# A change to a kernel

A Trainium2 kernel in raw Bass. Each change is traced through the code before it is run; then its result is given, and at the end why.

## The inputs

From the reference program:

~~~python
kernel_name = 'mk_gnn_preln_d2_gnn_r32_10fe89'
~~~

The reference program's inputs, by name, type and shape:

~~~text
x: float32 [50000, 128]
src: int32 [50000]
dst: int32 [50000]
edge_attr_64: float32 [50000, 64]
L0_gnn_Wq: float32 [128, 128]
L0_gnn_bq: float32 [128]
L0_gnn_Wk: float32 [128, 128]
L0_gnn_bk: float32 [128]
L0_gnn_Wv: float32 [128, 128]
L0_gnn_bv: float32 [128]
L0_gnn_Wskip: float32 [128, 128]
L0_gnn_bskip: float32 [128]
L1_gnn_W_kernel: float32 [128, 256]
L1_gnn_W_bias: float32 [256]
L1_gnn_We_kernel: float32 [64, 128]
L1_gnn_We_bias: float32 [128]
~~~

## The kernel

This version passes the check below. Parts that the changes do not touch are left out, as marked.

~~~python
from contextlib import ExitStack
import numpy as np
import concourse.bass as bass
from concourse import mybir
from concourse.alu_op_type import AluOpType as ALU
F32 = mybir.dt.float32
BF16 = mybir.dt.bfloat16
I32 = mybir.dt.int32
ACT = mybir.ActivationFunctionType
AX_X = mybir.AxisListType.X
N, D, E, HEADS, DE = 50000, 128, 50000, 4, 64
CH = D // HEADS
NODES = 100
TILES = N // NODES
# ... lines 15 to 23 left out
ROWS = 125
# ... lines 25 to 43 left out
    def plus(self, n):
        return Batch(self.off + n, self.i)
# ... lines 46 to 55 left out
def wait(eng, sem, value):
    if isinstance(value, int) and value <= 0:
        return
    eng.wait_ge(sem, value)
# ... lines 60 to 63 left out
def steps(eng, body, first, last):
# ... lines 65 to 68 left out
    with eng.Fori(0, rounds) as i:
# ... lines 70 to 73 left out
def build(nc, x, edges, ea, Wq, bq, Wk, bk, Wv, bv, Ws, bs, W1, b1, We, be, out):
    x1 = nc.dram_tensor("x1_rows", (N, D), F32, kind="Internal").ap()
    starts_dram = nc.dram_tensor("window_starts", (2 * TG, ROWS), I32, kind="Internal").ap()
    with ExitStack() as ctx:
# ... lines 78 to 117 left out
        unsorted = sb("unsorted", [1, 3])
# ... lines 119 to 124 left out
        chunk_hi = sb("chunk_hi", [1, TILES])
# ... lines 126 to 184 left out
        ps_dv, ps_misc, ps_agg, ps_mT = banks[4], banks[5], banks[6], banks[7]
        ps_pair = [ps_agg, ps_mT]
# ... lines 187 to 200 left out
        list_step = sem("list_step")
        falls_summed = sem("falls_summed")
        long_done = [sem("L0_long_done"), sem("L1_long_done")]
        class Layer:
            def __init__(self, n):
                def s(name):
                    return sem(f"L{n}_{name}")
                self.win = [s("win_loaded0"), s("win_loaded1")]
                self.xn = [[s("nodes_loaded0"), s("nodes_loaded1")], [s("last_nodes_loaded0"), s("last_nodes_loaded1")]]
                self.ea = [s("edge_feat_loaded0"), s("edge_feat_loaded1")]
                self.gat = [s("gathered0"), s("gathered1")]
                self.stored = [s("stored0"), s("stored1")]
                self.idx = s("idx_step")
                self.turned_idx = s("idx_turned")
                self.pair_free = s("pair_free")
                self.cols = s("gather_cols_ready")
                self.small_turn = s("small_turn_starts")
                self.member = s("member_built")
                self.bn = s("bn_stats_done")
                self.stat = s("stat_step")
                self.seg = s("segment_step")
                self.spread = s("rows_spread")
                self.shift = s("shift_ready")
                self.relu = s("relu_done")
                self.hT = s("h_turned")
                self.hT_sb = s("h_turned_copied")
                self.mT = s("member_turned")
                self.mT_sb = s("member_turned_copied")
                self.qkv = s("qkv_ready")
                self.qkv_sb = s("qkv_copied")
                self.dv = s("skip_and_qe_ready")
                self.tile = s("tile_step")
                self.aT = s("alpha_turned")
                self.maxT = s("max_turned")
                self.mid = s("mid_step")
                self.exp = s("exp_done")
                self.agg = s("agg_ready")
                self.fin = s("fin_step")
                self.added = s("skip_added")
        class LongTiles:
            def __init__(self, n):
                def s(name):
                    return sem(f"L{n}_long_{name}")
                self.n = n
                self.rows = s("rows_loaded")
                self.edges = s("edges_loaded")
                self.feat = s("features_loaded")
                self.gathered = s("gathered")
                self.stored = s("stored")
                self.go = s("waits_over")
                self.dve_tile, self.act_tile, self.pe_tile = s("dve_tile"), s("act_tile"), s("pe_tile")
                self.dve, self.act, self.pe = s("dve_chunk"), s("act_chunk"), s("pe_chunk")
                self.first = {
                    "SP": [],
                    "Pool": [],
                    "DVE": [(self.dve_tile, T_DVE[n]), (self.dve, C_DVE[n])],
                    "Activation": [(self.act_tile, T_ACT[n]), (self.act, C_ACT[n])],
                    "PE": [(self.pe_tile, T_PE[n]), (self.pe, C_PE[n])],
                }
        L0, L1 = Layer(0), Layer(1)
        S0, S1 = LongTiles(0), LongTiles(1)
        block = ctx.enter_context(nc.Block())
        dst_rows = edges.rearrange("(r c) two -> r (c two)", c=ROWS)
        def long_tiles(eng, L, S, before, chunk, after):
            for p in range(2):
                eng.wait_ge(L.stored[p], 16 * (BATCHES // 2))
            eng.wait_ge(list_step, 12)
            count = eng.value_load(long_count[0:1, 0:1], min_val=0, max_val=TILES)
            cursor = eng.alloc_register(f"L{S.n}_cursor_{eng.engine.name}")
            chunks = eng.alloc_register(f"L{S.n}_chunks_{eng.engine.name}")
            eng.reg_mov(cursor, 0)
            eng.reg_mov(chunks, 1)
            for primed, by in S.first[eng.engine.name]:
                eng.sem_inc(primed, by)
            with eng.If(count > 0):
                with eng.Fori(1, count + 1) as i:
                    tile = eng.value_load(next_long[0:1, bass.ds(eng.snap(cursor), 1)], min_val=0, max_val=TILES - 1)
                    first = eng.value_load(first_chunk[0:1, bass.ds(tile, 1)], min_val=0, max_val=EROWS - 1)
                    end = eng.value_load(end_chunk[0:1, bass.ds(tile, 1)], min_val=1, max_val=EROWS)
                    if before:
                        before(i, tile, eng.snap(chunks))
                    with eng.Fori(first, end) as c:
                        if chunk:
                            chunk(c, tile, eng.snap(chunks))
                        eng.reg_add(chunks, chunks, 1)
                    if after:
                        after(i, tile, eng.snap(chunks))
                    eng.reg_mov(cursor, tile + 1)
        @block.sync
        def _(sp):
            for j, w in enumerate((Wq, Wk, Wv, Ws)):
                sp.dma_start(w0[:, j, :], w).then_inc(const_load, 16)
            sp.dma_start(w1[:], W1).then_inc(const_load, 16)
            sp.wait_ge(zeroed, 1)
            sp.dma_start(weaug[0:DE, 0:D], We).then_inc(const_load, 16)
            for j, b in enumerate((bq, bk, bv, bs)):
                sp.dma_start(brow[:, j, :], b.rearrange("(o n) -> o n", o=1)).then_inc(const_load, 16)
            sp.dma_start(brow[:, 4:6, :].rearrange("o j n -> o (j n)"),
                         b1.rearrange("(o n) -> o n", o=1)).then_inc(const_load, 16)
            sp.dma_start(berow[:], be.rearrange("(o n) -> o n", o=1)).then_inc(const_load, 16)
            with nc.allow_non_contiguous_dma(reason="400 words, once"):
                sp.dma_start(heads_i[:], edges.rearrange("(r c) two -> r c two", c=ROWS)[:, 0, 1:2]
                             .rearrange("r o -> o r")).then_inc(heads_load, 16)
            sp.dma_start(all_e[:], edges.rearrange("(r c) two -> r (c two)", c=EROWS)).then_inc(all_edges_load, 16)
            sp.wait_ge(list_step, 1)
            with nc.allow_non_contiguous_dma(reason="a word a partition, once"):
                sp.dma_start(next_e[0:ROWS - 1, :], edges.rearrange("(r c) two -> r c two", c=EROWS)[1:ROWS, 0, 1:2]
                             ).then_inc(all_edges_load, 16)
            sp.wait_ge(search, 9)
            sp.dma_start(starts_dram, st_i[:]).then_inc(starts_out, 16)
            sp.wait_ge(starts_out, 16)
            sp.dma_start(starts[0:1, 0:2 * TILES], starts_dram.rearrange("(o g) r -> o (g r)", o=1)
                         ).then_inc(starts_in, 16)
            sp.wait_ge(bias_step, 7)
            sp.dma_start(bsplit[0:3, :], bpart[0:1, :, :]).then_inc(bias_placed, 16)
            sp.dma_start(weaug[DE:DE + 1, :], bmsg[:]).then_inc(bias_placed, 16)
            sp.wait_ge(starts_in, 16)
            def batch_starts(k):
                _, found = nc.values_load_multi_w_load_instructions(
                    starts[0:1, bass.ds(k.count(B, 0), B)], engines=(sp.engine,), min_val=0, max_val=E - WIN,
                    skip_runtime_bounds_check_because="counts of edges, held to E - WIN where they were made")
                return found
            def windows(k):
                p = k.par
                wait(sp, L0.idx, k.plus(-2).count(N_IDX, 2))
                sp.wait_ge(starts_in, 16)
                for t, start in enumerate(batch_starts(k)):
                    sp.dma_start(rows_i[t:t + 1, p, :],
                                 edges[bass.ds(start, WIN), :].rearrange("(o e) two -> o (e two)", o=1)
                                 ).then_inc(L0.win[p], 16)
            def features(k):
# ... lines 332 to 401 left out
        def _(pool):
# ... lines 403 to 439 left out
            def add_skip(k):
# ... lines 441 to 443 left out
                pool.tensor_tensor(xo[:, p, :, :], xo[:, p, :, :], xsk[:, p, :, :], ALU.add).then_inc(L0.added, 1)
# ... lines 445 to 458 left out
            steps(pool, lambda k: gathers(L1, k, x1), 0, BATCHES - 1)
            long_tiles(pool, L1, S1, None, long_gather(S1, x1), None)
        @block.vector
        def _(dve):
            dve.memset(next_e[:], E).then_inc(list_step, 1)
            dve.memset(weaug[:], 0.0).then_inc(zeroed, 1)
            dve.memset(bsplit[:], 0.0).then_inc(zeroed, 1)
            dve.memset(ones_b[:], 1.0).then_inc(zeroed, 1)
            dve.memset(w1m[:], 0.0).then_inc(zeroed, 1)
            dve.memset(bmsg[:], 0.0).then_inc(zeroed, 1)
            dve.memset(st[:], 0.0).then_inc(zeroed, 1)
            dve.memset(hT[:], 0.0).then_inc(zeroed, 1)
            dve.memset(alpha[:], 0.0).then_inc(zeroed, 1)
            dve.memset(segm[:, :, 0:WIN + 1:WIN], -BIG).then_inc(zeroed, 1)
            dve.memset(eaw[:], 0.0).then_inc(zeroed, 1)
            dve.wait_ge(zeroed, 10)
            dve.memset(eaw[:, :, :, DE:DE + 1], 1.0).then_inc(zeroed, 1)
            dve.wait_ge(heads_load, 16)
            dve.tensor_copy(heads_f[:], heads_i[:]).then_inc(search, 1)
            dve.wait_ge(heads_spread, 1)
            dve.wait_ge(const_made, 10)
            for g in range(TG):
                ins = dve.tensor_scalar(cmp1[:, g, :], ps_misc[0:ROWS, 0:EROWS], thr[:, g:g + 1], None, ALU.is_lt)
            ins.then_inc(search, 1)
            dve.wait_ge(search, 2)
            dve.tensor_reduce(cnt1[:], cmp1[:], AX_X, ALU.add).then_inc(search, 1)
            dve.wait_ge(search, 3)
            dve.tensor_scalar(row_f[:], cnt1[:], -1.0, 0.0, ALU.add, ALU.max)
            dve.tensor_scalar(row_i[:], cnt1[:], -1.0, 0.0, ALU.add, ALU.max).then_inc(search, 1)
            dve.wait_ge(rows_gather, 16 * TG)
            for g in range(TG):
                ins = dve.tensor_scalar(cmp2[:, g, :], row_e[:, g, 1::2], thr[:, g:g + 1], None, ALU.is_lt)
            ins.then_inc(search, 1)
            dve.wait_ge(search, 5)
            dve.tensor_reduce(cnt2[:], cmp2[:], AX_X, ALU.add).then_inc(search, 1)
            dve.wait_ge(search, 6)
            dve.scalar_tensor_tensor(lo_f[:], row_f[:], float(ROWS), cnt2[:], ALU.mult, ALU.add).then_inc(search, 1)
            dve.wait_ge(search, 7)
            dve.tensor_scalar(st_f[:, 0:TG], lo_f[:], float(E - WIN), None, ALU.min)
            dve.tensor_copy(st_f[:, TG:2 * TG], lo_f[:]).then_inc(search, 1)
            dve.wait_ge(starts_turned, 1)
            dve.tensor_copy(st_i[:], ps_misc[0:2 * TG, 0:ROWS]).then_inc(search, 1)
            dve.wait_ge(all_edges_load, 32)
            dve.tensor_tensor(falls[:, 0:EROWS - 1], all_e[:, 3::2], all_e[:, 1:2 * EROWS - 1:2], ALU.is_lt)
            dve.tensor_tensor(falls[:, EROWS - 1:EROWS], next_e[:], all_e[:, 2 * EROWS - 1:2 * EROWS], ALU.is_lt
                              ).then_inc(list_step, 1)
            dve.wait_ge(list_step, 2)
            dve.tensor_reduce(falls_any[:], falls[:], AX_X, ALU.max).then_inc(list_step, 1)
            dve.memset(zeros[:], 0.0)
            dve.memset(starts[0:1, 2 * TILES:2 * TILES + 1], E)
            dve.wait_ge(const_load, 16 * 12)
            flat = brow[:].rearrange("o j n -> o (j n)")[:, 0:5 * D]
            dve.tensor_copy(bpart[:, 0, :], flat).then_inc(bias_step, 1)
            dve.wait_ge(bias_step, 1)
            dve.tensor_tensor(bres[:, 0, :], flat, bpart[:, 0, :], ALU.subtract).then_inc(bias_step, 1)
            dve.wait_ge(bias_step, 2)
            dve.tensor_copy(bpart[:, 1, :], bres[:, 0, :]).then_inc(bias_step, 1)
            dve.wait_ge(bias_step, 3)
            dve.tensor_tensor(bres[:, 1, :], bres[:, 0, :], bpart[:, 1, :], ALU.subtract).then_inc(bias_step, 1)
            dve.wait_ge(bias_step, 4)
            dve.tensor_copy(bpart[:, 2, :], bres[:, 1, :]).then_inc(bias_step, 1)
# ... lines 520 to 525 stand in the diff
                dve.wait_ge(starts_in, 16)
# ... lines 527 to 534 stand in the diff
                dve.tensor_scalar(is_long, run_len, float(WIN), unsorted[:, 0:1], ALU.is_gt, ALU.max
                                  ).then_inc(list_step, 1)
                dve.wait_ge(list_step, 5)
                dve.tensor_scalar(first_chunk[:], chunk_lo[:], 0.0, unsorted[:, 1:2], ALU.max, ALU.mult)
                dve.tensor_scalar(end_chunk[:], chunk_hi[:], unsorted[:, 2:3], float(EROWS), ALU.max, ALU.min
                                  ).then_inc(list_step, 1)
                dve.tensor_reduce(long_count_f[:], is_long, AX_X, ALU.add).then_inc(list_step, 1)
                dve.tensor_scalar(later, is_long, -NEVER, NEVER, ALU.mult, ALU.add).then_inc(list_step, 1)
                dve.wait_ge(list_step, 8)
                dve.tensor_copy(long_count[:], long_count_f[:]).then_inc(list_step, 1)
                dve.tensor_tensor(later, later, tile_no[:], ALU.add).then_inc(list_step, 1)
                dve.wait_ge(list_step, 10)
                dve.tensor_tensor_scan(later_min[:, ::-1], zeros[:, ::-1], later[:, ::-1], 2 * NEVER,
                                       ALU.add, ALU.min).then_inc(list_step, 1)
                dve.wait_ge(list_step, 11)
                dve.tensor_scalar(next_long[:], later_min[:], float(TILES - 1), None, ALU.min).then_inc(list_step, 1)
            def idx_rows(k):
                p = k.par
                dve.wait_ge(L0.win[p], k.half(16 * B, 16 * B))
                wait(dve, L0.turned_idx, k.plus(-2).count(1, 1))
                wait(dve, L0.spread, k.plus(-2).count(1, 1))
                pairs = rows_i[:, p, :].rearrange("b (e two) -> b e two", two=2)
                dve.tensor_copy(rows_f[:, p, 0, :], pairs[:, :, 0]).then_inc(L0.idx, 1)
                dve.tensor_scalar(rows_f[:, p, 1, :], pairs[:, :, 1], n0tab[:, bass.ds(k.count(1, 0), 1)], None,
                                  ALU.subtract).then_inc(L0.idx, 1)
            def idx_cols(k):
                dve.wait_ge(L0.turned_idx, k.count(1, 1))
                cols = bass.ds(k.count(B, 0), B)
                dve.tensor_copy(src_all[:, cols], ps_misc[:, 0:B]).then_inc(L0.idx, 1)
                dve.tensor_copy(drel_all[:, cols], ps_misc[:, B:2 * B]).then_inc(L0.idx, 1)
            def gather_cols(L, k):
                dve.wait_ge(L0.idx, k.count(N_IDX, 3))
                wait(dve, L.gat[k.par], k.half(16 * B, 0))
                dve.tensor_scalar(src_idx[:, k.par, :], src_all[:, bass.ds(k.count(B, 0), B)], 0, None, ALU.add
                                  ).then_inc(L.cols, 1)
            def segment_mask(k):
                p = k.par
                dve.wait_ge(L0.spread, k.count(1, 1))
                wait(dve, L0.seg, k.plus(-1).count(N_SEG, N_SEG))
                dve.tensor_copy(drep[:], ps_misc[0:BH, 0:WIN]).then_inc(L0.seg, 1)
                dve.wait_ge(L0.seg, k.count(N_SEG, 1))
                dve.tensor_tensor(dne[:], drep[:, 1:WIN], drep[:, 0:WIN - 1], ALU.not_equal).then_inc(L0.seg, 1)
                dve.wait_ge(L0.seg, k.count(N_SEG, 2))
                dve.tensor_scalar(segm[:, p, 1:WIN], dne[:], -BIG, None, ALU.mult).then_inc(L0.seg, 1)
            def members(L, k, first, last, used):
                p, tiles = k.par, last - first
                dve.wait_ge(L0.idx, k.count(N_IDX, 4))
                wait(dve, L.agg, used)
                dve.tensor_tensor(member[:, p, first:last, :],
                                  drel_all[:, bass.ds(k.count(B, first), tiles)].unsqueeze(2)
                                  .to_broadcast([128, tiles, NODES]),
                                  iota[:].unsqueeze(1).to_broadcast([128, tiles, NODES]), ALU.is_equal
                                  ).then_inc(L.member, 1)
            def source_stats(L, k, first=0, last=B):
                p = k.par
                if first == 0:
                    dve.wait_ge(L.gat[p], k.half(16 * B, 16 * B))
                    wait(dve, L.stat, k.plus(-2).count(N_STAT, 1))
                for t in range(first, last):
                    ins = dve.bn_stats(st[:, p, B + t, :], xs[:, p, t, :])
                if last == B:
                    ins.then_inc(L.bn, 1)
            def node_stats(L, k, part):
                p = k.par
                first, last = ((0, 2 * FIRST), (2 * FIRST, B))[part]
                dve.wait_ge(L.xn[part][p], k.half(16, 16))
                if part == 0:
                    wait(dve, L.stat, k.plus(-2).count(N_STAT, 1))
                for t in range(first, last):
                    ins = dve.bn_stats(st[0:NODES, p, t, :], xn[:, p, t, :])
                if part == 1:
                    ins.then_inc(L.bn, 1)
            def stat_math(n, p, c):
                if n == 0:
                    dve.tensor_tensor(ssum[:, c], st[:, p, c, 1], st[:, p, c, 4], ALU.add)
                    dve.tensor_tensor(sdif[:, c], st[:, p, c, 1], st[:, p, c, 4], ALU.subtract)
                    return dve.tensor_tensor(svar[:, c], st[:, p, c, 2], st[:, p, c, 5], ALU.add)
                if n == 1:
                    dve.scalar_tensor_tensor(sd2[:, c], sdif[:, c], 0.25, sdif[:, c], ALU.mult, ALU.mult)
                    return dve.tensor_scalar(sv2[:, c], svar[:, c], 1.0 / D, EPS, ALU.mult, ALU.add)
                if n == 2:
                    return dve.tensor_tensor(var[:, c], sd2[:, c], sv2[:, c], ALU.add)
                if n == 3:
                    return dve.tensor_scalar(guess[:, 0, c], var[:, c].bitcast(I32), -0.5, RSQRT_BITS,
                                             ALU.mult, ALU.add)
                if n == N_STAT:
                    return dve.scalar_tensor_tensor(shift[:, p, c], ssum[:, c], -0.5, rstd[:, p, c],
                                                    ALU.mult, ALU.mult)
                m = (n - 4) // 3
                y = guess[:, m % 2, c].bitcast(F32)
                if (n - 4) % 3 == 0:
                    return dve.tensor_tensor(nwt[:, 0, c], y, y, ALU.mult)
                if (n - 4) % 3 == 1:
                    return dve.scalar_tensor_tensor(nwt[:, 1, c], nwt[:, 0, c], -0.5, var[:, c], ALU.mult, ALU.mult)
                better = guess[:, (m + 1) % 2, c].bitcast(F32) if m < NEWTON - 1 else rstd[:, p, c]
                return dve.scalar_tensor_tensor(better, nwt[:, 1, c], 1.5, y, ALU.add, ALU.mult)
# ... lines 631 to 645 left out
            def segment_max(k):
# ... lines 647 to 649 left out
                dve.tensor_tensor_scan(fmax[:], segm[:, p, 0:WIN], ps_misc[0:BH, 0:WIN], -BIG, ALU.add, ALU.max
                                       ).then_inc(L0.mid, 1)
                dve.wait_ge(L0.mid, k.count(N_MID, 1))
                dve.tensor_tensor_scan(smax[:, ::-1], segm[:, p, 1:WIN + 1][:, ::-1], fmax[:, ::-1], -BIG,
                                       ALU.add, ALU.max).then_inc(L0.mid, 1)
# ... lines 655 to 659 left out
            def weigh(k):
# ... lines 661 to 664 left out
                dve.tensor_tensor(vw[:, p, :, 0:D].rearrange("e t (h c) -> e t h c", **split),
                                  qkv[:, p, :, 2 * D:3 * D].rearrange("e t (h c) -> e t h c", **split),
                                  vw[:, p, :, D:D + HEADS].unsqueeze(3).to_broadcast([128, B, HEADS, CH]),
                                  ALU.mult).then_inc(L0.mid, 1)
            def pair_scores(k, j):
# ... lines 670 to 674 left out
                dve.tensor_tensor(prod[:], ps_dv[:, 2 * D:4 * D].rearrange("e (t c) -> e t c", t=2),
                                  qkv[:, p, t2, D:2 * D], ALU.mult).then_inc(L0.tile, 1)
                if j == 0:
                    wait(dve, L0.added, k.plus(-2).count(1, 1))
                dve.tensor_tensor(xsk[:, p, t2, :], xn[:, p, t2, :],
                                  ps_dv[0:NODES, 0:2 * D].rearrange("e (t c) -> e t c", t=2), ALU.add
# ... lines 681 to 684 left out
                dve.tensor_reduce(alpha[:, p, 2 * HEADS * j:2 * HEADS * (j + 1)],
                                  prod[:].rearrange("e t (h c) -> e (t h) c", h=HEADS), AX_X, ALU.add
                                  ).then_inc(L0.tile, 1)
            def out_step(k, j, n):
# ... lines 689 to 696 left out
                if n == 0:
                    ins = dve.tensor_scalar(den[:, j % 2], a[:, :, D:D + HEADS], 1e-16, None, ALU.add)
                elif n == 1:
                    ins = dve.reciprocal(rden[:, j % 2], den[:, j % 2])
                else:
                    if j == 0:
                        wait(dve, L0.stored[p], k.half(16, 0))
                    ins = dve.tensor_tensor(xo[:, p, t2, :].rearrange("n t (h c) -> n t h c", h=HEADS),
                                            a[:, :, 0:D].rearrange("n t (h c) -> n t h c", h=HEADS),
                                            rden[:, j % 2].unsqueeze(3).to_broadcast([NODES, 2, HEADS, CH]), ALU.mult)
                ins.then_inc(L0.fin, 1)
            def step0(k):
                this, prev, nxt, nxt2, nxt3 = (exists(k.plus(n)) for n in (0, -1, 1, 2, 3))
                def outs(*pairs):
                    for n in range(3):
                        for j in pairs:
                            if prev:
                                out_step(k.plus(-1), j, n)
                def stats(*numbers):
                    for n in numbers:
                        if nxt:
                            stat_step(L0, k.plus(1), n)
                if prev:
                    pair_scores(k.plus(-1), PAIRS - 1)
                if nxt:
                    source_stats(L0, k.plus(1), 5, B)
                    node_stats(L0, k.plus(1), 0)
                if prev:
                    segment_max(k.plus(-1))
                if nxt:
                    node_stats(L0, k.plus(1), 1)
                stats(0)
                if prev:
                    below_max(k.plus(-1))
                stats(1)
                if this:
                    pair_scores(k, 0)
                stats(2, 3, 4, 5)
                if prev:
                    weigh(k.plus(-1))
                stats(6, 7, 8, 9)
                if this:
                    pair_scores(k, 1)
                stats(10, 11)
                outs(0)
                stats(12, 13)
                if nxt:
                    segment_mask(k.plus(1))
                if nxt3:
                    idx_rows(k.plus(3))
                outs(1, 2)
                if this:
                    pair_scores(k, 2)
                if nxt:
                    members(L0, k.plus(1), 0, 6, k.plus(-1).count(PAIRS, 3))
                if nxt3:
                    idx_cols(k.plus(3))
                    gather_cols(L0, k.plus(3))
                outs(3, 4)
                if this:
                    pair_scores(k, 3)
                if nxt:
                    members(L0, k.plus(1), 6, B, k.plus(-1).count(PAIRS, PAIRS))
                if nxt2:
                    source_stats(L0, k.plus(2), 0, 5)
            for n in range(2):
                idx_rows(Batch(n))
                idx_cols(Batch(n))
                gather_cols(L0, Batch(n))
# ... lines 766 to 777 stand in the diff
                t2 = slice(2 * j, 2 * j + 2)
                a = ps_self[q][0:NODES, 0:2 * D].rearrange("n (t c) -> n t c", t=2)
                m = ps_msg[q][0:NODES, 0:2 * (D + 4)].rearrange("n (t c) -> n t c", t=2)
                if n == 0:
                    dve.wait_ge(L1.qkv, k.count(B, 2 * j + 2))
                    wait(dve, L1.tile, k.count(N_OUT, 3 * j))
                    dve.tensor_tensor(yself[:], xn[:, p, t2, :], a, ALU.add).then_inc(L1.tile, 1)
                elif n == 1:
                    dve.tensor_scalar(deg[:], m[:, :, D:D + 1], 1.0, None, ALU.max).then_inc(L1.tile, 1)
                else:
                    dve.wait_ge(L1.tile, k.count(N_OUT, 3 * j + 2))
                    if j == 0:
                        wait(dve, L1.stored[p], k.half(16, 0))
                    for t in range(2):
                        ins = dve.scalar_tensor_tensor(xo[:, p, 2 * j + t, :], m[:, t, 0:D], deg[:, t, :],
                                                       yself[:, t, :], ALU.mult, ALU.add)
                    ins.then_inc(L1.tile, 1)
            def step1(k):
                nxt, nxt2, nxt3 = (exists(k.plus(n)) for n in (1, 2, 3))
                def sums(j, first):
                    for n in range(3):
                        sum_step(k, j, n)
                        if nxt and first is not None:
                            stat_step(L1, k.plus(1), first + n)
                if nxt:
                    node_stats(L1, k.plus(1), 0)
                sums(0, None)
                if nxt:
                    node_stats(L1, k.plus(1), 1)
                    stat_step(L1, k.plus(1), 0)
                sums(1, 1)
                if nxt:
                    for n in range(4, 9):
                        stat_step(L1, k.plus(1), n)
                    for n in range(9, STAT_STEPS):
                        stat_step(L1, k.plus(1), n)
                if nxt3:
                    gather_cols(L1, k.plus(3))
                sums(2, None)
                if nxt:
                    members(L1, k.plus(1), 0, B, k.plus(-1).count(B, B))
                sums(3, None)
                if nxt2:
                    source_stats(L1, k.plus(2), 0, 5)
                sums(4, None)
                if nxt2:
                    source_stats(L1, k.plus(2), 5, B)
            def long_node_stats(S):
                def before(i, tile, n):
                    base = i * T_DVE[S.n]
                    dve.wait_ge(S.rows, i * 16)
                    dve.bn_stats(st[0:NODES, 0, 0, :], xn[:, 0, 0, :]).then_inc(S.dve_tile, 1)
                    for m in range(STAT_STEPS):
                        dve.wait_ge(S.dve_tile, base + (1 + m))
                        stat_math(m, 0, slice(0, 1)).then_inc(S.dve_tile, 1)
                    dve.memset(acc[:], 0.0).then_inc(S.dve_tile, 1)
                    dve.memset(run_max[:], -BIG).then_inc(S.dve_tile, 1)
                    dve.wait_ge(S.pe_tile, i * T_PE[S.n] + 2)
                    if S is S0:
                        ins = dve.tensor_tensor(xsk[:, 0, 0, :], xn[:, 0, 0, :], ps_dv[0:NODES, 0:D], ALU.add)
                    else:
                        ins = dve.tensor_tensor(yself[:, 0, :], xn[:, 0, 0, :], ps_self[0][0:NODES, 0:D], ALU.add)
# ... lines 840 to 856 left out
            def long_chunk0(c, tile, n):
# ... lines 858 to 860 left out
                dve.tensor_scalar(outside[:], member[0:ROWS, 0, 0, :], -1.0, BIG, ALU.add, ALU.mult).then_inc(S.dve, 1)
                long_source_stats(S, n, 3)
                dve.wait_ge(S.act, n * C_ACT[0] + 3)
                dve.tensor_tensor(prod[0:ROWS, 0, :], ps_dv[0:ROWS, 0:D], qkv[0:ROWS, 0, 0, D:2 * D], ALU.mult
                                  ).then_inc(S.dve, 1)
                dve.wait_ge(S.dve, base + 1)
                dve.tensor_reduce(alpha[0:ROWS, 0, 0:HEADS], prod[0:ROWS, 0, :].rearrange("e (h c) -> e h c", h=HEADS),
                                  AX_X, ALU.add).then_inc(S.dve, 1)
                dve.wait_ge(S.dve, base + 2)
                for h in range(HEADS):
                    ins = dve.scalar_tensor_tensor(masked[:, h, :], member[0:ROWS, 0, 0, :], alpha[0:ROWS, 0, h:h + 1],
                                                   outside[:], ALU.mult, ALU.add)
# ... lines 873 to 888 left out
                dve.tensor_tensor(vw[0:ROWS, 0, 0, 0:D].rearrange("e (h c) -> e h c", h=HEADS),
                                  qkv[0:ROWS, 0, 0, 2 * D:3 * D].rearrange("e (h c) -> e h c", h=HEADS),
                                  vw[0:ROWS, 0, 0, D:D + HEADS].unsqueeze(2).to_broadcast([ROWS, HEADS, CH]),
                                  ALU.mult).then_inc(S.dve, 1)
                dve.tensor_tensor(acc[:, 0:D].rearrange("n (h c) -> n h c", h=HEADS),
                                  acc[:, 0:D].rearrange("n (h c) -> n h c", h=HEADS),
                                  rescale[:].unsqueeze(2).to_broadcast([NODES, HEADS, CH]), ALU.mult)
                dve.tensor_tensor(acc[:, D:D + HEADS], acc[:, D:D + HEADS], rescale[:], ALU.mult).then_inc(S.dve, 1)
                dve.wait_ge(S.dve, base + 11)
                dve.wait_ge(S.pe, n * C_PE[0] + 5)
                dve.tensor_tensor(acc[:], acc[:], ps_agg[0:NODES, 0:D + HEADS], ALU.add).then_inc(S.dve, 1)
            def long_finish0(i, tile, n):
                S, base = S0, i * T_DVE[0] + (STAT_STEPS + 4)
                dve.wait_ge(S.dve, n * C_DVE[0])
                dve.tensor_scalar(den[:, 0, 0, :], acc[:, D:D + HEADS], 1e-16, None, ALU.add).then_inc(S.dve_tile, 1)
# ... lines 904 to 906 left out
                dve.tensor_tensor(xo[:, 0, 0, :].rearrange("n (h c) -> n h c", h=HEADS),
                                  acc[:, 0:D].rearrange("n (h c) -> n h c", h=HEADS),
                                  rden[:, 0, 0, :].unsqueeze(2).to_broadcast([NODES, HEADS, CH]), ALU.mult
                                  ).then_inc(S.dve_tile, 1)
                dve.wait_ge(S.dve_tile, base + 3)
                dve.tensor_tensor(xo[:, 0, 0, :], xo[:, 0, 0, :], xsk[:, 0, 0, :], ALU.add).then_inc(S.dve_tile, 1)
            def long_chunk1(c, tile, n):
# ... lines 914 to 916 left out
                dve.tensor_tensor(acc[:], acc[:], ps_msg[0][0:NODES, 0:D + HEADS], ALU.add).then_inc(S1.dve, 1)
            def long_finish1(i, tile, n):
# ... lines 919 to 921 left out
                dve.scalar_tensor_tensor(xo[:, 0, 0, :], acc[:, 0:D], deg[:, 0, :], yself[:, 0, :],
                                         ALU.mult, ALU.add).then_inc(S1.dve_tile, 1)
# ... lines 924 to 934 left out
        def _(act):
# ... lines 936 to 963 left out
            def copy_memberT(k, g):
# ... lines 965 to 968 left out
                nc.scalar.copy(memberT[:, k.par, t:t + n, :],
                               ps_mT[0:NODES, 0:n * WIN].rearrange("n (t e) -> n t e", e=WIN)).then_inc(L0.mT_sb, 1)
# ... lines 971 to 976 left out
            def step0(k):
                this, prev = exists(k), exists(k.plus(-1))
                for j in range(PAIRS):
# ... lines 980 to 989 left out
                    if prev and j == 1:
# ... lines 991 to 1030 left out
            def long_chunk0(c, tile, n):
# ... lines 1032 to 1034 left out
                nc.scalar.copy(memberT[:, 0, 0, 0:ROWS], ps_mT[0:NODES, 0:ROWS]).then_inc(S0.act, 1)
# ... lines 1036 to 1055 left out
        def _(pe):
# ... lines 1057 to 1062 left out
            pe.wait_ge(list_step, 3)
            nc.tensor.matmul(ps_mT[0:1, 0:1], falls_any[:], ones[0:ROWS, 0:1], start=True, stop=True
                             ).then_inc(falls_summed, 1)
# ... lines 1066 to 1086 left out
            def turn_members(k, g):
# ... lines 1088 to 1093 left out
                for n in range(min(4, B - t)):
                    last = nc.tensor.transpose(ps_mT[0:NODES, n * WIN:(n + 1) * WIN], member[:, p, t + n, :], ident[:])
# ... lines 1096 to 1112 left out
                    kv = ps_qkv[n % 2][:, D:3 * D]
                    nc.tensor.matmul(kv, hT[:, j, t, 1, :], w0[:, 1:3, :].rearrange("c j n -> c (j n)"),
                                     start=True, stop=False)
                    nc.tensor.matmul(kv, ones_b[:], bsplit[:, D:3 * D], start=False, stop=True
                                     ).then_inc(L0.qkv, 1)
            def skip_and_qe(k, j):
                p = k.par
                pe.wait_ge(L0.hT_sb, k.count(PAIRS, j + 1))
                if j == 0:
                    wait(pe, L0.tile, k.plus(-1).count(N_TILE, N_TILE))
                else:
                    pe.wait_ge(L0.tile, k.count(N_TILE, 3 * j - 1))
                for t in range(2):
                    sk = ps_dv[:, t * D:(t + 1) * D]
                    nc.tensor.matmul(sk, hT[:, j, t, 0, :], w0[:, 3, :], start=True, stop=False)
                    nc.tensor.matmul(sk, ones_b[:], bsplit[:, 3 * D:4 * D], start=False, stop=True)
                pe.wait_ge(L0.qkv_sb, k.count(B, 2 * j + 2))
                if j == 0:
                    pe.wait_ge(L0.mT_sb, k.count(3, 3))
                for t in range(2):
                    last = nc.tensor.matmul(ps_dv[:, (2 + t) * D:(3 + t) * D], memberT[:, p, 2 * j + t, :],
                                            qkv[0:NODES, p, 2 * j + t, 0:D], start=True, stop=True)
                last.then_inc(L0.dv, 1)
            def turn_alpha(k):
                pe.wait_ge(L0.tile, k.count(N_TILE, N_TILE))
                if exists(k.plus(3)):
                    pe.wait_ge(L0.idx, k.plus(3).count(N_IDX, N_IDX))
                elif exists(k.plus(1)):
                    pe.wait_ge(L0.seg, k.plus(1).count(N_SEG, 1))
                nc.tensor.transpose(ps_misc[:, 0:WIN], alpha[:, k.par, :], ident[:]).then_inc(L0.aT, 1)
            def turn_max(k):
                pe.wait_ge(L0.mid, k.count(N_MID, 2))
                pe.sem_inc(L0.small_turn, 1)
                nc.tensor.transpose(ps_misc[:, 0:BH], smax[:], ident[0:BH, 0:BH]).then_inc(L0.maxT, 1)
            def aggregate(k, j):
                p = k.par
                pe.wait_ge(L0.mid, k.count(N_MID, 4))
                if j == 1 and exists(k.plus(1)):
                    pe.wait_ge(L0.mT_sb, k.plus(1).count(3, 3))
                wait(pe, L0.fin, k.count(N_FIN, fin_count(j - 2, 2)) if j > 1 else
                     k.plus(-1).count(N_FIN, fin_count((4, 3)[j], 2)))
                for t in range(2):
                    last = nc.tensor.matmul(ps_pair[j % 2][0:NODES, t * (D + 4):(t + 1) * (D + 4)],
                                            member[:, p, 2 * j + t, :], vw[:, p, 2 * j + t, :],
                                            start=True, stop=True)
                last.then_inc(L0.agg, 1)
            def step0(k):
                this, prev = exists(k), exists(k.plus(-1))
                for j in range(PAIRS):
                    ahead, a = pairs_ahead(k, j + 1)
                    if this and exists(ahead):
                        turn_h(ahead, a)
                    if this and j == 0:
                        turn_members(k, 0)
                    if prev and j > 2:
                        aggregate(k.plus(-1), 2 * j - 5)
                        aggregate(k.plus(-1), 2 * j - 4)
                    behind, a = pairs_ahead(k, j - 1)
                    if exists(behind) and (this or j == 0):
                        skip_and_qe(behind, a)
                    if this and j == 0:
# ... lines 1174 to 1187 stand in the diff
                        turn_alpha(k.plus(-1))
            for n in range(2):
                turn_idx(Batch(n))
            spread_rows(Batch(0))
            turn_idx(Batch(2))
            turn_h(Batch(0), 0)
            steps(pe, step0, 0, BATCHES)
            def turn_and_sum(k, t):
                p, q = k.par, (k.par * PAIRS + t // 2) % 2
                pe.wait_ge(L1.relu, k.count(2 * B, 2 * t + 2))
                if t == 0:
                    pe.wait_ge(L1.member, k.count(1, 1))
                    pe.wait_ge(L1.ea[p], k.half(16 * B, 16 * B))
                wait(pe, L1.hT_sb, k.count(B, t - 1))
                ps = ps_t1[t % 2]
                nc.tensor.transpose(ps[:, 0:NODES], hn[:, q, t % 2, :], ident[0:NODES, 0:NODES])
                nc.tensor.matmul(ps[:, NODES:2 * NODES], hs[:, q, t % 2, :], member[:, p, t, :], start=True, stop=True)
                nc.tensor.matmul(ps[:, 2 * NODES:3 * NODES], eaw[:, p, t, :], member[:, p, t, :],
                                 start=True, stop=True).then_inc(L1.agg, 1)
            def project1(k, t):
                j, q = t // 2, (k.par * PAIRS + t // 2) % 2
                pe.wait_ge(L1.hT_sb, k.count(B, t + 1))
                if t % 2 == 0:
                    wait(pe, L1.tile, k.count(3 * PAIRS, 3 * (j - 1)))
                a = ps_self[q][0:NODES, (t % 2) * D:(t % 2 + 1) * D]
                nc.tensor.matmul(a, aggT[:, t % 2, 0, :], w1[:, 0:D], start=True, stop=False)
                nc.tensor.matmul(a, ones_b[:, 0:NODES], bsplit[:, 4 * D:5 * D], start=False, stop=True)
                m = ps_msg[q][0:NODES, (t % 2) * (D + 4):(t % 2 + 1) * (D + 4)]
                nc.tensor.matmul(m, aggT[:, t % 2, 1, :], w1m[:], start=True, stop=False)
                nc.tensor.matmul(m, aggT[:, t % 2, 2, :], weaug[:], start=False, stop=True).then_inc(L1.qkv, 1)
            def step1(k):
                for j in range(PAIRS):
                    ahead, a = pairs_ahead(k, j + 1)
                    for t in range(2):
                        project1(k, 2 * j + t)
                        if exists(ahead):
                            turn_and_sum(ahead, 2 * a + t)
            def long_rows_projected(S):
                def before(i, tile, n):
                    pe.wait_ge(S.act_tile, i * T_ACT[S.n] + 1)
                    nc.tensor.transpose(ps_hT[0][:, 0:NODES], hn[:, 0, 0, :], ident[0:NODES, 0:NODES]
                                        ).then_inc(S.pe_tile, 1)
                    pe.wait_ge(S.act_tile, i * T_ACT[S.n] + 2)
                    rows = hT[:, 0, 0, 0, 0:NODES]
                    if S is S0:
                        targets = ((ps_qkv[0], w0[:, 0, :], 0), (ps_dv, w0[:, 3, :], 3 * D))
                    else:
                        targets = ((ps_self[0], w1[:, 0:D], 4 * D),)
                    for to, w, b in targets:
                        nc.tensor.matmul(to[0:NODES, 0:D], rows, w, start=True, stop=False)
                        last = nc.tensor.matmul(to[0:NODES, 0:D], ones_b[:, 0:NODES], bsplit[:, b:b + D],
                                                start=False, stop=True)
                    last.then_inc(S.pe_tile, 1)
                return before
            def long_chunk0(c, tile, n):
                S, dve_base = S0, n * C_DVE[0] + (STAT_STEPS + 4)
                pe.wait_ge(S.act, n * C_ACT[0] + 1)
                nc.tensor.transpose(ps_hT[0][:, 0:ROWS], hs[0:ROWS, 0, 0, :], ident[0:ROWS, 0:ROWS])
                nc.tensor.transpose(ps_mT[0:NODES, 0:ROWS], member[0:ROWS, 0, 0, :], ident[0:ROWS, 0:ROWS]
                                    ).then_inc(S.pe, 1)
                pe.wait_ge(S.act, n * C_ACT[0] + 2)
# ... lines 1249 to 1296 left out
~~~

## The check

Each version is built for the chip and then run in the instruction-level simulator with its race detector on. The run must end, and the outputs must be finite and agree with the reference within bounds. A version can fail by a data race, a semaphore race, a deadlock, NaN or inf, wrong values, a read of memory that it has not written, or a refusal by the build. The simulator fills memory that was never written with NaN and refuses most reads of bytes that still belong to an earlier tile. The race detector takes semaphore waits and drains, with what follows from them, as order. Queue order serves between TensorE's matmuls and transposes, except in the row-tile case below; on another engine it does not order a compute instruction's write after an earlier compute instruction's read, whatever the distance. It also counts as data races, when nothing orders them, two engines on one PSUM bank and 32-partition quadrant, reads included; two matmuls from different row tiles of one tiling mode into one bank and quadrant; and two Pool instructions in which different Q7 cores both read or both write the same 16 partitions, the cores being counted from each operand's start partition. A wait on an engine's compute instruction covers its earlier compute instructions. Most reads of SBUF or PSUM bytes last written under another tensor's name are refused, padding included.

## Change 1, to the kernel above

~~~diff
--- before.py
+++ after.py
@@ -520,6 +520,8 @@
             dve.tensor_tensor(bmsg[:, 0:D], brow[:, 5, :], berow[:], ALU.add).then_inc(bias_step, 1)
             dve.memset(bmsg[:, D:D + 1], 1.0).then_inc(bias_step, 1)
             dve.tensor_copy(w1m[:, 0:D], w1[:, D:2 * D]).then_inc(bias_step, 1)
+            dve.wait_ge(falls_summed, 1)
+            dve.tensor_scalar(unsorted[:, 0:1], ps_mT[0:1, 0:1], 1.0, None, ALU.min).then_inc(list_step, 1)
             def list_long_tiles():
                 lo = starts[0:1, TILES:2 * TILES]
                 hi = starts[0:1, TILES + 1:2 * TILES + 1]
@@ -527,8 +529,6 @@
                 dve.tensor_tensor(run_len, hi, starts[0:1, 0:TILES], ALU.subtract)
                 dve.tensor_scalar(chunk_lo[:], lo, 1.0 / ROWS, -1.0, ALU.mult, ALU.add)
                 dve.tensor_scalar(chunk_hi[:], hi, 1.0 / ROWS, 2.0, ALU.mult, ALU.add)
-                dve.wait_ge(falls_summed, 1)
-                dve.tensor_scalar(unsorted[:, 0:1], ps_mT[0:1, 0:1], 1.0, None, ALU.min).then_inc(list_step, 1)
                 dve.wait_ge(list_step, 4)
                 dve.tensor_scalar(unsorted[:, 1:2], unsorted[:, 0:1], -1.0, 1.0, ALU.mult, ALU.add)
                 dve.tensor_scalar(unsorted[:, 2:3], unsorted[:, 0:1], float(EROWS), None, ALU.mult)
@@ -766,12 +766,12 @@
             segment_mask(Batch(0))
             idx_rows(Batch(2))
             idx_cols(Batch(2))
-            list_long_tiles()
             members(L0, Batch(0), 0, 6, 0)
             members(L0, Batch(0), 6, B, 0)
             all_stats(L0, Batch(0))
             gather_cols(L0, Batch(2))
             source_stats(L0, Batch(1), 0, 5)
+            list_long_tiles()
             steps(dve, step0, 0, BATCHES)
             def sum_step(k, j, n):
                 p, q = k.par, (k.par * PAIRS + j) % 2
@@ -1174,14 +1174,14 @@
                         turn_members(k, 1)
                     if prev and j == 1:
                         turn_max(k.plus(-1))
-                    if prev and j == 2:
-                        aggregate(k.plus(-1), 0)
                     if j == 2 and exists(k.plus(1)):
                         spread_rows(k.plus(1))
                     if this:
                         project(k, j)
                     if this and j == 0:
                         turn_members(k, 2)
+                    if prev and j == 2:
+                        aggregate(k.plus(-1), 0)
                     if j == 3 and exists(k.plus(3)):
                         turn_idx(k.plus(3))
                     if prev and j == 0:
~~~

### Trace

1. Hunks in order.
 - Hunk 1 adds `dve.wait_ge(falls_summed, 1)` and the `unsorted[:, 0:1]` write from `ps_mT[0:1, 0:1]` (bank 7, quadrant 0, `list_step` +1) ahead of the definition of `list_long_tiles`.
 - Hunk 2 removes the same two lines from inside `list_long_tiles`.
 - Hunk 3 moves the call `list_long_tiles()` from after `idx_cols(Batch(2))` to just before `steps(dve, step0, ...)`.
 - Hunk 4 (PE `step0`) moves `aggregate(k.plus(-1), 0)` at j == 2 from before `spread_rows(k.plus(1))` and `project(k, 2)` to after them. It touches `ps_pair[0]` = `ps_agg`, `L0.agg`, `L0.mid` and `L0.fin`.

2. Values of `list_step`. DVE increments: memset of `next_e` 1, falls 2, `falls_any` 3, and now `unsorted` 4. Inside the function, `is_long` gives 5, `end_chunk` 6, `long_count_f` 7, `later` 8, `long_count` 9, `later` add 10, scan 11, `next_long` 12. The internal waits are 4, 5, 8, 10, 11 and the outer one is 12. The order of increments is unchanged, all on DVE. SP waits for 1 and PE for 3, both reached earlier.

3. Can PE reach `falls_summed` before DVE's new wait? PE does `pe.wait_ge(list_step, 3)` and then the matmul. Lines 1057 to 1062 are left out, as are 1066 to 1086. In the old code DVE waited after `segment_mask(Batch(0))` and `idx_cols(Batch(2))`; now it waits earlier, right after the bias steps. The matmul needs `falls_any`, `ones` and whatever PE waits for in 1057-1062. `starts_turned` is needed by DVE before `list_step` 2, so that transpose is ahead of it on PE. `falls_any` comes from DVE before `const_load` and the bias. Nothing visible after the new wait feeds that matmul. PE's `turn_idx(Batch(0))` comes after it in program order. No cycle appears.

4. The bank: is `ps_mT` overwritten between the matmul and the read? Members' transposes (`turn_members(0, 0)`) write `ps_mT[0:NODES, ...]` in PE `step0(0)`, after `L0.member` reaches 1, presumably (lines 1088 to 1093 are left out). Before, DVE read `ps_mT` ahead of `members(L0, Batch(0), ...)`, so that wait ordered PE after the read. Now the read is ahead still further, before `segment_mask` and before `members`. Had the whole function moved down without the read, the read would race with `turn_members`; hunk 1 closes that.

5. `unsorted` itself: `[1, 3]`, columns 1 and 2 written after `wait_ge(list_step, 4)`, which covers column 0. `dve.tensor_scalar(is_long, ..., unsorted[:, 0:1], ...)` needs column 0 and `run_len`. Formerly the wait for 4 came on an instruction after `run_len`, `chunk_lo` and `chunk_hi`, so its completion covered those three. Now `list_step` reaches 4 before they are issued. What orders the readers of `run_len`? The sequence is: `run_len` subtract (no inc), `chunk_lo` (no inc), `chunk_hi` (no inc), `wait_ge(list_step, 4)`, already satisfied, `unsorted[:, 1:2]` and `[:, 2:3]`, then possibly an inc and a wait.

6. Lines around it: the diff shows up to `unsorted[:, 2:3], ... None, ALU.mult)` with no `.then_inc`, and then the printed line `dve.tensor_scalar(is_long, run_len, float(WIN), unsorted[:, 0:1], ALU.is_gt, ALU.max).then_inc(list_step, 1)`. Numbering: after.py line 527 is `run_len`'s neighbourhood, and the before lines 527 to 534 run from `dve.tensor_tensor(run_len...` through `unsorted[:, 2:3]`: 527 `run_len`, 528 `chunk_lo`, 529 `chunk_hi`, 530 wait, 531 tensor_scalar, 532 wait 4, 533, 534. Line 535 is `is_long`. So no wait stands between `run_len` and `is_long` except the stale value 4.

7. Does anything else order the write of `run_len` before its read by `is_long`? Same engine, three or four DVE instructions later, with no semaphore. The Trainium skill's VectorE page says a same-engine read-after-write is not made safe by the DRAIN, though one intervening DVE op removed the stale read when measured. The check says that the race detector takes semaphore waits and drains as order, and that on another engine than TensorE queue order does not order a write after an earlier read, whatever the distance. That sentence names write-after-read only; for read-after-write the passing code gives evidence: is there a no-wait pair at distance? In `sum_step`, `yself` is written at n = 0 and read at n = 2 behind `wait_ge(L1.tile, 3j + 2)`, covering `deg` too. `stat_math` steps carry waits.

8. Other dependants. `chunk_lo` and `chunk_hi` are read after `wait_ge(list_step, 5)`, on `is_long`'s increment, which covers earlier instructions. `is_long`'s read of `run_len` is the only exposed one. `run_len` and `is_long` may be views of shared storage (lines left out), which does not help. The three intervening or adjacent ops are `chunk_lo`, `chunk_hi`, `unsorted[:, 1:2]` and `unsorted[:, 2:3]`: four instructions, each reading SBUF only.

9. Hunk 4. `aggregate(k-1, 0)` waits `L0.mid` = 4 (`weigh`), issued by DVE after `below_max` and `pair_scores(k, 0)`. DVE's `pair_scores(k, 1)` needs `skip_and_qe(k, 1)`, issued at PE j = 2 after this point in either order, and `outs(0)` follows it. `project(k, 2)` needs hT copies and `qkv_sb`, from ACT, not from agg 0. `spread_rows` writes `ps_misc`; its waits are left out, but `segment_max`/`turn_max` precede it on both sides. At k = BATCHES only the aggregate runs. `ps_agg` is not named by `project`. No cycle is visible.

10. Moving the list later delays only `list_step` 12, awaited by `long_tiles` after all batches. `chunk_lo`, `starts` and `later` have no other printed user. Weighing: hunks 3 and 4 look closed; the certain change is the lost completion wait between `run_len` and `is_long`, an unordered read-after-write on DVE present on every schedule. The forecast is a data race; the remaining doubt is whether the detector counts a VectorE read four instructions behind its write.

Verdict before the run: it fails with a data race (chance of passing: 20 in 100).

### Result

The version failed with a data race.

~~~text
RaceCondition: Single-core race (core 0)
READ(sb_cmp1) without proper synchronization with prior op WRITE(sb_cmp1) which is DVE instruction #106, but this READ is only synchronized with DVE instructions through #98.
Prior Instruction I-3821 : DVE TensorTensor wait:S[starts_in]>=16 out=[dt.float32@sb_cmp1_set:[[1600, 1], [1, 500]]] in=[dt.int32@sb_starts_set+501:[[1001, 1], [1, 500]], dt.int32@sb_starts_set:[[1001, 1], [1, 500]]] op=AluOpType.subtract 
Current Instruction I-3827 : DVE TensorScalarPtr out=[dt.float32@sb_cmp1_set+500:[[1600, 1], [1, 500]]] in=[dt.float32@sb_cmp1_set:[[1600, 1], [1, 500]], 128, dt.float32@sb_unsorted_set:[[3, 1], [1, 1]]] op0=AluOpType.is_gt reverse0=False op1=AluOpType.max reverse1=False apply_transpose=False is_tensor_scalar_addr=False is_scalar_tensor_tensor=False is_tensor_tensor_scan=False negate_second_output=False  update:S[list_step]++1
~~~

## Trying a fix

Steps 5 to 8 found it: DVE #106, I-3821, writes `run_len` in `sb_cmp1`, and I-3827, `is_long`, reads it synchronized only through #98, because the early `unsorted` write already gives `list_step` 4. Count 4 belongs on `chunk_hi`.

~~~diff
--- before.py
+++ after.py
@@ -522,5 +522,5 @@
             dve.tensor_copy(w1m[:, 0:D], w1[:, D:2 * D]).then_inc(bias_step, 1)
             dve.wait_ge(falls_summed, 1)
-            dve.tensor_scalar(unsorted[:, 0:1], ps_mT[0:1, 0:1], 1.0, None, ALU.min).then_inc(list_step, 1)
+            dve.tensor_scalar(unsorted[:, 0:1], ps_mT[0:1, 0:1], 1.0, None, ALU.min)
             def list_long_tiles():
                 lo = starts[0:1, TILES:2 * TILES]
@@ -529,5 +529,5 @@
                 dve.tensor_tensor(run_len, hi, starts[0:1, 0:TILES], ALU.subtract)
                 dve.tensor_scalar(chunk_lo[:], lo, 1.0 / ROWS, -1.0, ALU.mult, ALU.add)
-                dve.tensor_scalar(chunk_hi[:], hi, 1.0 / ROWS, 2.0, ALU.mult, ALU.add)
+                dve.tensor_scalar(chunk_hi[:], hi, 1.0 / ROWS, 2.0, ALU.mult, ALU.add).then_inc(list_step, 1)
                 dve.wait_ge(list_step, 4)
                 dve.tensor_scalar(unsorted[:, 1:2], unsorted[:, 0:1], -1.0, 1.0, ALU.mult, ALU.add)
~~~

The wait for 4 then covers `chunk_hi` and everything before it on DVE: `run_len`, `chunk_lo` and `unsorted[:, 0:1]`. The total stays 12. The PSUM read stays ahead of `members`. The moved aggregate could have hidden a missing wait before `spread_rows`, but `skip_and_qe(k, 1)` waits for `L0.tile` from `pair_scores(k, 0)`, which follows `below_max`. Left-out sharing of storage is the remaining doubt. Chance of passing: 88 in 100.

The patched version passed the check.

The run confirms that putting count 4 on `chunk_hi` closes the race; the patched version was not run on a chip. It cures the fault and keeps all four hunks but for the increment in hunk 1, with no new wait and every later count unchanged. No printed wait for 4 stands before the list, so nothing visible is given up. The `run_len` subtract could carry the increment as well. That `skip_and_qe(k, 1)` runs at j = 2 rests on the left-out `pairs_ahead`.

## Why change 1 failed

The deciding rule is the check's own: on VectorE the detector takes semaphore waits and drains, with what follows from them, as order, so a read must be ordered after its writer by a drain, by a wait on the writer or on a later compute instruction of that engine, or by what follows from these. Before the change, the `unsorted[:, 0:1]` write stood after the subtract and carried the count that the next wait took.

On a chip, the Trainium skill's VectorE page says that DRAIN does not make a same-engine read-after-write safe, but that one intervening DVE op removed the stale read in the measured cases. Four stand here (`chunk_lo`, `chunk_hi` and two `unsorted` writes), so harm is unlikely; not run.

The trace in hindsight. Steps 5 and 6 decided it, and the message names exactly that pair.

- Step 7, "three or four DVE instructions later": `is_long` is the fifth DVE compute instruction after the subtract.
- Step 4, "moved down without the read": it should say with the read; a read left ahead of `members` does not race.
- Step 8, "The three intervening or adjacent ops": four intervene.
- Step 9, "issued at PE j = 2 after this point in either order": the printed `skip_and_qe(behind, a)` stands before both places of the `aggregate` call in the j = 2 round, so the moved call cannot hold it up there.
- Step 10, "four instructions behind its write": five.
- Step 10, "`chunk_lo`, `starts` and `later` have no other printed user": SP's `batch_starts` also reads `starts`, harmlessly.

The result settles the doubt in steps 7 and 10: distance on VectorE does not count as order for a read after a write. Steps 3, 4 and 9 rested partly on left-out lines. The patched version keeps the moved call and the moved `aggregate`, and the check found no fault in them together; neither was run alone.

To carry over. When an incrementing instruction is moved earlier on its own engine, list every un-incremented instruction it used to follow and now precedes, and check that a drain, or a wait that still covers that instruction, stands between each one's accesses and any later access that conflicts with them.
